# Softplus finished on the scalar engine in the spread and half stages, with the overflow clamp replaced by summed exponentials that feed the fallback flag

A Trainium2 kernel in raw Bass, reviewed for correctness before it was run.

## The reference

~~~python
import numpy as np
import jax
import jax.numpy as jnp
def _softmax(x, axis=-1):
    return jax.nn.softmax(x, axis=axis)
def _gelu(x):
    return jax.nn.gelu(x, approximate=True)
def _silu(x):
    return jax.nn.silu(x)
def _sigmoid(x):
    return jax.nn.sigmoid(x)
def _layernorm(x, axis=-1, eps=1e-05):
    m = jnp.mean(x, axis=axis, keepdims=True)
    v = jnp.var(x, axis=axis, keepdims=True)
    return (x - m) / jnp.sqrt(v + eps)
def _scatter_add(tgt, idx, src, axis=0):
    return tgt.at[idx].add(src)
def _segment_sum(src, seg, n):
    return jax.ops.segment_sum(src, seg, n)
kernel_name = 'mk_gnn_resnorm_d2_gnn_r8_538fb1'
def setup_inputs(seed: int=0):
    np.random.seed(seed)
    _w = jnp.asarray
    def _rec_inputs():
        import jax
        import jax.numpy as jnp
        _gk = jax.random.key(seed)
        x = -0.0005121 + 1.001 * jax.random.normal(jax.random.fold_in(_gk, 1), (6250, 64), jnp.float32)
        _s = jax.random.randint(jax.random.fold_in(_gk, 2), (100000,), 0, 6250, jnp.int32)
        _d = jax.random.randint(jax.random.fold_in(_gk, 3), (100000,), 0, 6250, jnp.int32)
        _loop = jnp.arange(6250, dtype=jnp.int32)
        src = jnp.concatenate([_s, _d, _loop])
        dst = jnp.concatenate([_d, _s, _loop])
        _o = jnp.argsort(dst, stable=True)
        src = src[_o]
        dst = dst[_o]
        edge_attr_64 = -5.3897e-05 + 0.999841 * jax.random.normal(jax.random.fold_in(_gk, 11), (206250, 64), jnp.float32)
        return (x, src, dst, edge_attr_64)
    x, src, dst, edge_attr_64 = _rec_inputs()
    def _L0_gnn_setup():
        import jax, jax.numpy as jnp
        import numpy as np
        N_NODES = 6250
        N_EDGES = 50000
        DIM = 64
        HEADS = 4
        BN_EPS = 1e-05
        def glorot(key, shape, fan_in, fan_out):
            std = np.sqrt(6.0 / (fan_in + fan_out))
            return jax.random.uniform(key, shape, jnp.float32, -std, std)
        def segment_softmax(a, seg, num_segments):
            m = jax.ops.segment_max(a, seg, num_segments=num_segments)
            e = jnp.exp(a - m[seg])
            s = jax.ops.segment_sum(e, seg, num_segments=num_segments)
            return e / (s[seg] + 1e-16)
        key = jax.random.key(seed)
        ks = jax.random.split(key, 6)
        x = jax.random.normal(ks[0], (N_NODES, DIM), jnp.float32)
        edge_attr = jax.random.normal(ks[1], (N_EDGES, DIM), jnp.float32)
        edge_index = jax.random.randint(ks[2], (2, N_EDGES), 0, N_NODES, jnp.int64)
        W = glorot(ks[3], (2 * DIM, HEADS * DIM), 2 * DIM, HEADS * DIM)
        att = glorot(ks[4], (1, HEADS, 2 * DIM), 2 * DIM, 1)
        bias = jnp.zeros((DIM,), jnp.float32)
        bn_gamma = jnp.ones((HEADS,), jnp.float32)
        bn_beta = jnp.zeros((HEADS,), jnp.float32)
        return {'x': x, 'edge_attr': edge_attr, 'W': W, 'att': att, 'bias': bias, 'bn_gamma': bn_gamma, 'bn_beta': bn_beta, 'edge_index': edge_index}
    _L0_gnn_all = _L0_gnn_setup()
    _L0_gnn_in = {k: v for k, v in _L0_gnn_all.items() if k in ('W', 'att', 'bias', 'bn_gamma', 'bn_beta')}
    del _L0_gnn_all
    def _L1_gnn_setup():
        import jax, jax.numpy as jnp
        import numpy as np
        N_NODES = 12500
        def gcn_conv(x, src, dst, W, b):
            n = x.shape[0]
            h = x @ W
            ones = jnp.ones(src.shape[0], dtype=x.dtype)
            deg = jax.ops.segment_sum(ones, dst, num_segments=n)
            dinv = jnp.where(deg > 0, jax.lax.rsqrt(deg), 0.0)
            norm = dinv[src] * dinv[dst]
            msgs = h[src] * norm[:, None]
            out = jax.ops.segment_sum(msgs, dst, num_segments=n)
            return out + b
        key = jax.random.key(seed)
        ks = jax.random.split(key, 4)
        d = 64
        n_edges = 156250
        x = jax.random.normal(ks[0], (N_NODES, d), dtype=jnp.float32)
        edge_index = jax.random.randint(ks[1], (2, n_edges), 0, N_NODES, dtype=jnp.int64)
        W1 = jax.random.normal(ks[2], (d, d), dtype=jnp.float32) / np.sqrt(d)
        b1 = jnp.zeros((d,), dtype=jnp.float32)
        W2 = jax.random.normal(ks[3], (d, d), dtype=jnp.float32) / np.sqrt(d)
        b2 = jnp.zeros((d,), dtype=jnp.float32)
        return {'x': x, 'edge_index': edge_index, 'W1': W1, 'b1': b1, 'W2': W2, 'b2': b2}
    _L1_gnn_all = _L1_gnn_setup()
    _L1_gnn_in = {k: v for k, v in _L1_gnn_all.items() if k in ('W1', 'b1', 'W2', 'b2')}
    del _L1_gnn_all
    return {'x': x, 'src': src, 'dst': dst, 'edge_attr_64': edge_attr_64, 'L0_gnn_W': _L0_gnn_in['W'], 'L0_gnn_att': _L0_gnn_in['att'], 'L0_gnn_bias': _L0_gnn_in['bias'], 'L0_gnn_bn_gamma': _L0_gnn_in['bn_gamma'], 'L0_gnn_bn_beta': _L0_gnn_in['bn_beta'], 'L1_gnn_W1': _L1_gnn_in['W1'], 'L1_gnn_b1': _L1_gnn_in['b1'], 'L1_gnn_W2': _L1_gnn_in['W2'], 'L1_gnn_b2': _L1_gnn_in['b2']}
def reference(x, src, dst, edge_attr_64, L0_gnn_W, L0_gnn_att, L0_gnn_bias, L0_gnn_bn_gamma, L0_gnn_bn_beta, L1_gnn_W1, L1_gnn_b1, L1_gnn_W2, L1_gnn_b2):
    import jax
    import jax.numpy as jnp
    def _L0_gnn_ref(x, edge_attr, W, att, bias, bn_gamma, bn_beta, edge_index):
        import jax, jax.numpy as jnp
        import numpy as np
        N_NODES = 6250
        N_EDGES = 50000
        DIM = 64
        HEADS = 4
        BN_EPS = 1e-05
        def glorot(key, shape, fan_in, fan_out):
            std = np.sqrt(6.0 / (fan_in + fan_out))
            return jax.random.uniform(key, shape, jnp.float32, -std, std)
        def segment_softmax(a, seg, num_segments):
            m = jax.ops.segment_max(a, seg, num_segments=num_segments)
            e = jnp.exp(a - m[seg])
            s = jax.ops.segment_sum(e, seg, num_segments=num_segments)
            return e / (s[seg] + 1e-16)
        act = jax.nn.softplus
        i, j = (edge_index[0], edge_index[1])
        x_i = x[i]
        x_j = x[j]
        out_i = act(jnp.concatenate([x_i, edge_attr], -1) @ W).reshape(-1, HEADS, DIM)
        out_j = act(jnp.concatenate([x_j, edge_attr], -1) @ W).reshape(-1, HEADS, DIM)
        alpha = act((jnp.concatenate([out_i, out_j], -1) * att).sum(-1))
        mu = alpha.mean(0)
        var = alpha.var(0)
        alpha = (alpha - mu) * jax.lax.rsqrt(var + BN_EPS) * bn_gamma + bn_beta
        alpha = act(alpha)
        alpha = segment_softmax(alpha, i, N_NODES)
        msg = out_j * alpha[:, :, None]
        aggr = jax.ops.segment_sum(msg, i, num_segments=N_NODES)
        out = aggr.mean(1) + bias
        return out
    def _L1_gnn_ref(x, edge_index, W1, b1, W2, b2):
        import jax, jax.numpy as jnp
        import numpy as np
        N_NODES = 12500
        def gcn_conv(x, src, dst, W, b):
            n = x.shape[0]
            h = x @ W
            ones = jnp.ones(src.shape[0], dtype=x.dtype)
            deg = jax.ops.segment_sum(ones, dst, num_segments=n)
            dinv = jnp.where(deg > 0, jax.lax.rsqrt(deg), 0.0)
            norm = dinv[src] * dinv[dst]
            msgs = h[src] * norm[:, None]
            out = jax.ops.segment_sum(msgs, dst, num_segments=n)
            return out + b
        n = x.shape[0]
        loop = jnp.arange(n, dtype=edge_index.dtype)
        src = jnp.concatenate([edge_index[0], loop])
        dst = jnp.concatenate([edge_index[1], loop])
        h = gcn_conv(x, src, dst, W1, b1)
        h = gcn_conv(h, src, dst, W2, b2)
        return jax.nn.relu(h)
    edge_index = jnp.stack([src, dst])
    x = _layernorm(x + _L0_gnn_ref(x, edge_attr_64, L0_gnn_W, L0_gnn_att, L0_gnn_bias, L0_gnn_bn_gamma, L0_gnn_bn_beta, edge_index), axis=-1)
    x = _layernorm(x + _L1_gnn_ref(x, edge_index, L1_gnn_W1, L1_gnn_b1, L1_gnn_W2, L1_gnn_b2), axis=-1)
    return x
_drawn_inputs = setup_inputs
def setup_inputs(seed=0):
    import zlib
    import numpy as np
    out = dict(_drawn_inputs(seed))
    spreads = {'L0_gnn_bias': (0.0, 0.1),
     'L0_gnn_bn_gamma': (1.0, 0.6),
     'L0_gnn_bn_beta': (0.0, 0.8),
     'L1_gnn_b1': (0.0, 0.1),
     'L1_gnn_b2': (0.0, 0.1)}
    factors = {}
    for name, (base, spread) in spreads.items():
        noise = np.random.default_rng([zlib.crc32(name.encode()), seed]).standard_normal(out[name].shape)
        drawn = base * np.exp(spread * noise) if base else spread * noise
        out[name] = jnp.asarray(drawn.astype(out[name].dtype))
    for name, factor in factors.items():
        out[name] = (out[name] * factor).astype(out[name].dtype)
    return out
~~~

## The kernel before

This version passed the check below.

Parts that the change does not touch are left out, as marked.

~~~python
import concourse.bass as bass
from concourse import mybir
from contextlib import ExitStack
fp32 = mybir.dt.float32
bf16 = mybir.dt.bfloat16
i32 = mybir.dt.int32
ALU = mybir.AluOpType
ACT = mybir.ActivationFunctionType
AX = mybir.AxisListType
P = 128
D = 64
H = 4
C = H * D
K = 8
UT = 2
BU = 6
PRE = 3
BC = 7
GD = 8
GB = P // GD
GT = 3
WIN = 42
PARTS = 3
RW = C + D + 2
NR_BUF = 4
GQ = GB // NR_BUF
CODE = 1024
EXACT = 256
RANGE = 60.0
fp16 = mybir.dt.float16
CAP_SP = 20.0
BN_EPS = 1e-5
LN_EPS = 1e-5
class Sizes:
    def __init__(self, nodes, edges):
        self.N, self.E = nodes, edges
        self.NB = -(-nodes // (P * BC)) * BC
        self.HB = self.NB + 1
        self.NG = 2 * -(-edges // (2 * P * K))
        self.rem = edges - (self.NG - 1) * P * K
        assert self.rem > 0 and self.rem < P * K and self.rem % K
# ... lines 42 to 100 left out
def gnn_kernel(nc, x, src, dst, ea, W, att, bias, gamma, beta, W1, b1, W2, b2, out):
    z = Sizes(x.shape[0], src.shape[0])
    NB, HB = z.NB, z.HB
# ... lines 104 to 109 left out
    def sb(ctx, name, shape, dt):
        return ctx.enter_context(nc.sbuf_tensor(own(name), shape, dt))
    def ps(ctx, name, shape, dt):
        return ctx.enter_context(nc.psum_tensor(own(name), shape, dt))
    def sem(ctx, name):
# ... lines 115 to 117 left out
        stages[ctx].append(nc.alloc_semaphore(own(name)))
# ... lines 119 to 122 left out
    with top:
        m = {"x_in": x}
        m["rows"] = [nc.dram_tensor(f"rows{h}", (P * n, RW), fp32).ap() for h, n in enumerate(z.TTR)]
        m["rows_d"] = nc.dram_tensor("rows_d", (P * z.TTD, 2), fp32).ap()
        m["ptab"] = nc.dram_tensor("ptab", (HB * P * PARTS, C), bf16).ap()
        m["dlow"] = nc.dram_tensor("dlow", (P, z.NG * K), bf16).ap()
        m["blk"] = nc.dram_tensor("blk", (3, P * z.UC), i32).ap()
        m["pairs"] = nc.dram_tensor("pairs", (z.NG * P * K + GT * P, 2), fp32).ap()
        m["start"] = nc.dram_tensor("start", (1, z.NR), i32).ap()
        m["adj"] = nc.dram_tensor("adj", (NB, P, NB * P), bf16).ap()
        m["gtab"] = [nc.dram_tensor(f"gtab{n}", (NB * P, D), fp32).ap() for n in range(2)]
# ... lines 134 to 139 left out
        m["tri"] = sb(top, "tri", [P, P], bf16)
        m["onesb"] = sb(top, "onesb", [P, P], bf16)
        m["onesf"] = sb(top, "onesf", [P, P], fp32)
        m["W2d"] = sb(top, "W2d", [P, C], fp32)
        m["blkS"] = sb(top, "blkS", [1, 2, max(z.NU, z.NUD)], i32)
        m["base"] = sb(top, "base", [P, 3, HB], fp32)
        m["deg"] = sb(top, "deg", [P, NB], fp32)
        m["dinv"] = sb(top, "dinv", [P, NB], fp32)
        m["bad"] = sb(top, "bad", [P, 1], fp32)
        m["flag"] = sb(top, "flag", [1, 2], i32)
        m["xn"] = sb(top, "xn", [P, NB, D], fp32)
        m["hi_dst"] = sb(top, "hi_dst", [P, z.NG * K], bf16)
        m["lo"] = sb(top, "lo", [P, z.NG * K], fp32)
        m["src"] = sb(top, "src", [P, z.NG * K], i32)
        with ExitStack() as lists:
            m["ioc"] = sb(lists, "ioc", [P, z.GC], fp16)
            m["hi_src"] = sb(lists, "hi_src", [P, z.NG * K], bf16)
            m["nlo"] = sb(lists, "nlo", [P, z.NG * K], fp32)
            m["dst"] = sb(lists, "dst", [P, z.NG * K], i32)
            m["codes"] = sb(lists, "codes", [P, z.NR], fp32)
            m["wsc"] = sb(lists, "wsc", [P, z.NG], fp32)
            m["lastu"] = sb(lists, "lastu", [1, 2, HB], i32)
            m["startS"] = sb(lists, "startS", [1, z.NR], i32)
            key_stage(nc, z, m, sb, ps, sem, x, src, dst)
            table_stage(nc, z, m, sb, ps, sem, W)
            spread_stage(nc, z, m, sb, ps, sem, ea)
        degree_stage(nc, z, m, sb, ps, sem)
        with ExitStack() as edge:
            m["nloA"] = sb(edge, "nloA", [P, z.TT], fp32)
            m["alpha"] = sb(edge, "alpha", [P, z.TT, H], fp32)
            m["top"] = sb(edge, "top", [P, H], fp32)
            with nc.If(nc.values_load(m["flag"][0:1, 0:1], min_val=0, max_val=1)):
                edge_stage(nc, z, m, sb, ps, sem, att, W)
                sort_stage(nc, z, m, sb, ps, sem)
                degree_stage(nc, z, m, sb, ps, sem)
            with nc.Else():
                half_stage(nc, z, m, sb, ps, sem, att)
            softmax_stage(nc, z, m, sb, ps, sem, gamma, beta)
            with nc.If(nc.values_load(m["flag"][0:1, 1:2], min_val=0, max_val=1)):
                node_max_stage(nc, z, m, sb, ps, sem)
            weight_stage(nc, z, m, sb, ps, sem)
            m["acc"] = sb(edge, "acc", [P, HB, C + H], fp32)
            message_stage(nc, z, m, sb, ps, sem)
            node_stage(nc, z, m, sb, ps, sem, bias)
        with ExitStack() as conv:
            m["hn"] = sb(conv, "hn", [P, NB, D], fp32)
# ... lines 186 to 197 left out
def key_stage(nc, z, m, sb, ps, sem, x, src, dst):
    NB, HB, NG, T = z.NB, z.HB, z.NG, z.NG * K
    with ExitStack() as ctx:
# ... lines 201 to 341 left out
        def _(eng):
# ... lines 343 to 431 left out
            for n in range(3):
                eng.tensor_reduce(cnt[:, n, :], psc[n][:, 0:K * HB].rearrange("p (k h) -> p h k", h=HB),
                                  AX.X, ALU.add).then_inc(v, c.up() and 1)
            eng.tensor_copy(cnt8[:, :], psq[0:GB, 0:HB]).then_inc(group_counts, 1)
            eng.wait_ge(v, c.n)
            eng.tensor_tensor_scan(first[:, :], m["onesf"][:, 0:HB], cnt[:, 2, :], 0.0, ALU.mult,
                                   ALU.add).then_inc(v, c.up() and 1)
            eng.wait_ge(group_counts, 1)
            eng.tensor_reduce(full8[:, :], cnt8[:, 0:NB], AX.X, ALU.max).then_inc(v, c.up() and 1)
            eng.wait_ge(v, c.n)
            eng.tensor_scalar(full8[:, :], full8[:, :], float(GT * P), None, ALU.is_gt).then_inc(v, c.up() and 1)
            eng.tensor_tensor(first[:, :], first[:, :], cnt[:, 2, :], ALU.subtract).then_inc(v, c.up() and 1)
            eng.wait_ge(v, c.n)
            eng.tensor_tensor(m["bad"][0:GB, :], m["bad"][0:GB, :], full8[:, :], ALU.add).then_inc(v, c.up() and 1)
            eng.wait_ge(within, 1)
            eng.tensor_tensor(st8[:, :], psw[0:GB, 0:NB], first[0:GB, 0:NB], ALU.add).then_inc(starts_ready, 1)
# ... lines 448 to 475 left out
            for n in range(3):
                eng.tensor_reduce(blkf[:, n, :], cmp[:, n, :, :], AX.X, ALU.add).then_inc(v, c.up() and 1)
            eng.wait_ge(v, c.n)
            eng.tensor_scalar(blki[:, :, :], blkf[:, :, :], float(NB), None, ALU.min).then_inc(blk_ready, 1)
        @block.tensor
        def _(eng):
# ... lines 482 to 512 left out
def spread_stage(nc, z, m, sb, ps, sem, ea):
    NB, HB, NG = z.NB, z.HB, z.NG
    PW = PARTS * WIN
    LO, DST = C + D, C + D + 1
    with ExitStack() as ctx:
# ... lines 518 to 541 left out
        ea_in = [sem(ctx, f"ea_in{j}") for j in range(2)]
        ea_kept = sem(ctx, "ea_kept")
        sent = [sem(ctx, f"sent{s}") for s in range(NR_BUF)]
        low_in = [sem(ctx, f"low_in{j}") for j in range(2)]
        win_in = [sem(ctx, f"win_in{j}") for j in range(2)]
        pair_in, cols_made, built, copied = ([sem(ctx, f"{n}{q}") for q in range(GQ)] for n in (
            "pair_in", "cols_made", "built", "copied"))
        oh_ready, ohT_made, ranked, summed, idx_ready, turned_ready, evacuated = (sem(ctx, n) for n in (
            "oh_ready", "ohT_made", "ranked", "summed", "idx_ready", "turned_ready", "evacuated"))
        pre_ready, exp_done, ln_done, out_ready = ([sem(ctx, f"{n}S{h}") for h in range(2)] for n in (
            "pre_ready", "exp_done", "ln_done", "out_ready"))
        code_ready = sem(ctx, "code_ready")
        deg_ready = sem(ctx, "deg_ready")
        stored = [sem(ctx, f"adj_stored{u}") for u in range(2)]
        block = ctx.enter_context(nc.Block())
        full, tail = z.rem // K, z.rem % K
        ea_g = ea[0:(NG - 1) * P * K, :].rearrange("(g p k) d -> g p k d", p=P, k=K)
        last = ea[(NG - 1) * P * K:z.E, :]
        low_g = m["dlow"].rearrange("p t -> (p t)").rearrange("(g o e) -> g o e", o=1, e=P * K)
        def step(b, s):
            return NR_BUF * b + s
        def later(b, s, d):
# ... lines 564 to 584 left out
        def _(eng):
            def load_ea(b, s):
                t = step(b, s)
                j = s % 2
                wait(eng, turned_ready, t - 1)
                wait(eng, ea_kept, t - 1)
                to = eaS[j][:, :, :]
                if isinstance(t, int) and t == NG - 1:
# ... lines 593 to 606 left out
            def load_window(b, s):
                j = s % 2
                t = step(b, s)
                d = eng.value_load(m["dst"][0:1, span(t * K, 1)], min_val=0, max_val=z.N - 1)
                wait(eng, pre_ready[1], t - 1)
                eng.dma_start(win[j][0:PW, :], m["ptab"][bass.ds(d * PARTS, PW), :]).then_inc(win_in[j], 16)
            def load_pairs(b, s, q):
# ... lines 614 to 645 left out
        def _(eng):
            def scatter(b, s, h=1):
                t = step(b, s)
                eng.wait_ge(ea_kept, t + 1)
                eng.wait_ge(idx_ready, t + 1)
                for o in out_ready:
                    eng.wait_ge(o, t + 1)
                eng.sem_inc(begun, 1)
                for k in range(K):
                    eng.indirect_dma_start(
                        out=m["rows"][h], out_offset=bass.IndirectOffsetOnAxis(ap=idx[s][:, k:k + 1], axis=0),
                        in_=rows[s][:, k, :], in_offset=None).then_inc(sent[s], 16)
            def blocks(b, h):
                for s in range(NR_BUF):
# ... lines 660 to 665 left out
        def _(eng):
# ... lines 667 to 675 left out
            def windows(b, s):
                j = s % 2
                t = step(b, s)
                eng.wait_ge(low_in[j], (turns(b, s) + 1) * 16)
                wait(eng, pre_ready[1], t - 1)
                eng.tensor_scalar(ohT[j][0:PW, :, :].rearrange("p l k -> p (l k)"), low[j][0:PW, :],
                                  m["wsc"][0:PW, span(t, 1)], None, ALU.is_equal).then_inc(ohT_made, 1)
# ... lines 683 to 701 left out
                                  psr[:, K * HB:(K + 1) * HB], ALU.add).then_inc(summed, 1)
                own(eng.tensor_tensor(ranks[:, :, :], ranks[:, :, :], oh[j][:, 0:K, :], ALU.mult), 1)
                own(eng.tensor_reduce(posf[:, :], ranks[:, :, :], AX.X, ALU.add), 2)
                own(eng.tensor_copy(posi[:, :], posf[:, :]), 3)
                eng.tensor_scalar(lane[:, :], posi[:, :], P - 1, None, ALU.bitwise_and).then_inc(v, count.up() and 1)
                own(eng.tensor_scalar(tile[:, :], posi[:, :], 7, None, ALU.arith_shift_right), 4)
                assert count.n == steps
                eng.scalar_tensor_tensor(idx[s][:, :], lane[:, :], float(z.TTR[h]), tile[:, :], ALU.mult, ALU.add)\
                   .then_inc(idx_ready, 1)
            def guard(b, s, h):
                t = step(b, s)
                eng.wait_ge(ln_done[h], t + 1)
                for q in range(2):
                    ins = eng.scalar_tensor_tensor(
                        rows[s][:, 4 * h + q:4 * h + q + 3:2, 0:C],
                        lg[h][:, q, :].rearrange("p (a c) -> p a c", c=C), CAP_SP,
                        pre[h][:, q, :].rearrange("p (a c) -> p a c", c=C), ALU.min, ALU.max)
                ins.then_inc(out_ready[h], 1)
            def codes(b, s, q):
                t = step(b, s)
                r = q % 2
                eng.wait_ge(pair_in[q], (t + 1) * 16)
                o, c = before(t, q, 2, GQ)
                wait(eng, built[o], c)
                eng.tensor_scalar(code[r][:, :], pair[q][:, :, 1], m["codes"][:, span(t * GQ + q, 1)], None,
                                  ALU.subtract).then_inc(code_ready, 1)
            def column(b, s, q, k):
# ... lines 729 to 741 left out
            def body(b, s, h=1):
# ... lines 743 to 749 left out
                        else:
                            codes(b, s, 2)
                rank(b, s, h, between)
                if dense(b):
                    for k in range(GT):
                        column(b, s, 2, k)
                if exists(*nxt):
                    hots(*nxt)
                    windows(*nxt)
                guard(b, s, 0)
                if dense(b):
                    adj(b, s, 3)
                guard(b, s, 1)
                if dense(nxt[0]):
                    adj(*nxt, 0)
            def blocks(b, h):
                for s in range(NR_BUF):
                    body(b, s, h)
            for j in range(2):
                eng.memset(oh[j][:, K, :], 0.0).then_inc(cleared, 1)
            hots(0, 0)
            windows(0, 0)
# ... lines 772 to 775 left out
        def _(eng):
# ... lines 777 to 783 left out
                        eng.wait_ge(stored[u], (b - u) * 8)
                    wait(eng, deg_ready, b - 1)
                eng.wait_ge(built[q], t + 1)
                eng.activation(cnts[u][:, :, GQ * s + q, :], psa[r][:, 0:z.GC].rearrange("p (t d) -> p t d", d=GD),
                               ACT.Copy).then_inc(copied[q], 1)
            def softplus(b, s, h):
                t = step(b, s)
                eng.wait_ge(pre_ready[h], t + 1)
                wait(eng, out_ready[h], t)
                eng.activation(lg[h][:, :, :], pre[h][:, :, :], ACT.Exp).then_inc(exp_done[h], 1)
                eng.wait_ge(exp_done[h], t + 1)
                eng.activation(lg[h][:, :, :], lg[h][:, :, :], ACT.Ln, bias=1.0).then_inc(ln_done[h], 1)
            def evacuate(b, s):
                t = step(b, s)
                eng.wait_ge(turned_ready, t + 1)
                wait(eng, pre_ready[1], t - 1)
                eng.activation(eaT[s % 2][:, :, :], turned[:, :, :], ACT.Copy).then_inc(evacuated, 1)
                wait(eng, sent[s], b * 16 * K)
                eng.wait_ge(ea_in[s % 2], ea_landed(b, s))
                eng.activation(rows[s][:, :, C:C + D], eaS[s % 2][:, :, :], ACT.Copy).then_inc(ea_kept, 1)
            def body(b, s, u=None):
                nxt = later(b, s, 1)
# ... lines 806 to 813 left out
                if u is not None:
                    keep(b, s, 2, u)
                    keep(b, s, 3, u)
                    if s == NR_BUF - 1:
                        for q in range(GQ):
                            eng.wait_ge(copied[q], step(b, s) + 1)
                        to = m["adj"][b] if isinstance(b, int) else m["adj"][bass.ds(b, 1)].rearrange("o p c -> (o p) c")
                        eng.dma_start(to, cnts[u][:, :, :, :].rearrange("p s g d -> p (s g d)")).then_inc(stored[u], 16)
# ... lines 822 to 836 left out
        def _(eng):
# ... lines 838 to 859 left out
                for d in range(1, K + 1):
                    mm = eng.matmul(psr[:, d * HB:(K + 1) * HB], m["onesb"][:, :],
                                    oh[j][:, 0:K + 1 - d, :].rearrange("p k h -> p (k h)"),
                                    start=False, stop=(d == K), skip_group_check=True)
                mm.then_inc(ranked, 1)
            def product(b, s, h):
                j = s % 2
                t = step(b, s)
                eng.wait_ge(evacuated, t + 1)
                wait(eng, out_ready[h], t)
                for a in range(2):
                    for q in range(2):
                        eng.matmul(pre[h][:, q, a * C:(a + 1) * C], eaT[j][q * D:(q + 1) * D, 2 * h + a, :],
                                   m["W2d"][q * D:(q + 1) * D, :], start=(a == 0), stop=False, skip_group_check=True)
                eng.wait_ge(ohT_made, t + 1)
                eng.wait_ge(win_in[j], (turns(b, s) + 1) * 16)
                for a in range(2):
                    for q in range(2):
                        mm = eng.matmul(pre[h][:, q, a * C:(a + 1) * C], ohT[j][0:PW, :, 4 * h + 2 * a + q],
                                        win[j][0:PW, :], start=False, stop=True, skip_group_check=True)
                mm.then_inc(pre_ready[h], 1)
            def adj(b, s, q):
                t = step(b, s)
# ... lines 883 to 919 left out
def sort_stage(nc, z, m, sb, ps, sem):
    HB, NG, T = z.HB, z.NG, z.NG * K
    n_sort = NG // 2
    with ExitStack() as ctx:
# ... lines 924 to 952 left out
        def _(eng):
# ... lines 954 to 956 left out
            def scatter(i):
                for j in range(2):
                    eng.wait_ge(idx_ready[j], i + 1)
                    eng.sem_inc(begun, 1)
                    for k in range(K):
                        eng.indirect_dma_start(
                            out=m["rows_d"], out_offset=bass.IndirectOffsetOnAxis(ap=idx[j][:, k:k + 1], axis=0),
                            in_=rows[j][:, k, :], in_offset=None).then_inc(sent[j], 16)
            rounds(eng, n_sort, scatter)
            for j in range(2):
                eng.wait_ge(sent[j], n_sort * 16 * K)
        @block.vector
        def _(eng):
# ... lines 970 to 981 left out
            def rank(i, j):
                g = (2 * i + j) * K
                step = Count()
                def own(ins):
                    ins.then_inc(v, step.up() and 1)
                    eng.wait_ge(v, (i * 2 + j) * steps + step.n)
                wait(eng, sent[j], i * 16 * K)
                eng.tensor_copy(rows[j][:, :, 0].bitcast(i32), m["src"][:, span(g, K)])
# ... lines 990 to 1107 left out
def table_stage(nc, z, m, sb, ps, sem, W):
    HB = z.HB
    with ExitStack() as ctx:
# ... lines 1111 to 1160 left out
        def set_up(block):
            fills = [(h, t) for h in range(2) for t in range(z.groups[h] * K, z.TTH[h], 5 * UT)]
            @block.gpsimd
            def _(eng):
# ... lines 1165 to 1170 left out
                for h, t in fills:
                    n = min(5 * UT, z.TTH[h] - t)
                    eng.dma_start(rows[h][:, t:t + n, :], fill[:, 0:n, :]).then_inc(filled, 16)
                eng.wait_ge(filled, 16 * (1 + len(fills)))
                for h in range(2):
                    for b in range(HB):
                        u = eng.value_load(m["lastu"][0:1, h, b:b + 1], min_val=0, max_val=z.NUH[h] + HB - 1)
                        eng.dma_start(rows[h][:, bass.ds(u * UT, UT), :], fill[:, 0:UT, :]).then_inc(filled, 16)
                eng.wait_ge(filled, 16 * (1 + len(fills) + 2 * HB))
        chunk_transform(nc, z, ctx, sb, ps, sem, m, "tab", m["xn"], Wsb[0:D, :], w_dma, C, finish, each, set_up)
def half_stage(nc, z, m, sb, ps, sem, att):
    HB, NU = z.HB, z.NU
    n_it = NU // BU
    with ExitStack() as ctx:
# ... lines 1185 to 1191 left out
        attb = sb(ctx, "attb", [P, 2, H, D], fp32)
        junk = [sb(ctx, f"junk{q}", [P, UT * H, 2, D], bf16) for q in range(2)]
        sums = sb(ctx, "sums", [P, BU * UT * H], fp32)
        turned = [ps(ctx, f"turned{q}", [P, 512], fp32) for q in range(2)]
        psx = [t[:, 0:P] for t in turned]
        pso = [t[:, UT * P:UT * P + UT * P // 2].bitcast(bf16) for t in turned]
        pre = [ps(ctx, f"pre{q}", [P, UT, 2 * C], fp32) for q in range(PRE)]
        def sems(name, n=BU):
            return [sem(ctx, f"{name}{j}") for j in range(n)]
        row_in, ea_kept, one_ready, x_turned, o_turned, x_evac, o_evac, pre_ready, exp_done, ln_done, \
            sp_ready, sp_read = (sems(s) for s in (
                "row_in", "ea_kept", "one_ready", "x_turned", "o_turned", "x_evac", "o_evac",
                "pre_ready", "exp_done", "ln_done", "sp_ready", "sp_read"))
        att_in = sem(ctx, "att_in")
        parts_in = sem(ctx, "parts_in")
        keeping = sem(ctx, "keeping")
        kept = sem(ctx, "sums_kept")
        block = ctx.enter_context(nc.Block())
        rows = [r.rearrange("(p t) c -> p t c", p=P) for r in m["rows"]]
        def tiles(i, j, h):
            h = int(i >= z.its[0]) if isinstance(i, int) else h
            return rows[h][:, span(((i - h * z.its[0]) * BU + j) * UT, UT)]
# ... lines 1214 to 1216 left out
        def _(eng):
# ... lines 1218 to 1222 left out
            def body(i, h):
                for j in range(BU):
                    wait(eng, sp_read[j], i)
                    eng.dma_start(buf[j][:, :, 0, :], tiles(i, j, h)).then_inc(row_in[j], 16)
            paired_parts(eng, z.its, body)
        @block.gpsimd
        def _(eng):
            def body(i, h):
                for j in range(BU):
                    o, c = before(i, j, 2, BU)
                    eng.wait_ge(row_in[j], (i + 1) * 16)
                    wait(eng, x_turned[o], c)
                    eng.sem_inc(keeping, 1)
                    eng.tensor_copy(eaC[j % 2][:, :, :], buf[j][:, :, 0, C:C + D]).then_inc(ea_kept[j], 1)
            paired_parts(eng, z.its, body)
        @block.vector
        def _(eng):
            def places(i, j):
                q = j % PRE
                o, c = before(i, j, PRE, BU)
                eng.wait_ge(row_in[j], (i + 1) * 16)
                wait(eng, o_turned[o], c)
                for k in range(UT):
                    ins = eng.tensor_scalar(one[q][:, k, :], m["io128b"][:, :], buf[j][:, k, 0, C + D:C + D + 1], 0.0,
                                            ALU.add, ALU.is_equal)
                ins.then_inc(one_ready[j], 1)
                eng.tensor_copy(m["nloA"][:, span((i * BU + j) * UT, UT)], buf[j][:, :, 0, C + D])
            def finish(i, j):
                q = j % 2
                eng.wait_ge(ln_done[j], i + 1)
                eng.scalar_tensor_tensor(buf[j][:, :, 1, 0:C], lg[j % PRE][:, :, :], CAP_SP,
                                         pre[j % PRE][:, :, 0:C], ALU.min, ALU.max).then_inc(sp_ready[j], 1)
                eng.wait_ge(sp_ready[j], i + 1)
                if j == 0:
                    wait(eng, kept, i)
                for k in range(UT):
                    for h in range(H):
                        n = (j * UT + k) * H + h
                        ins = eng.tensor_tensor_reduce(junk[q][:, k * H + h, :, :],
                                                       buf[j][:, k, :, h * D:(h + 1) * D],
                                                       attb[:, :, h, :], 1.0, 0.0, ALU.mult, ALU.add,
                                                       sums[:, n:n + 1])
                ins.then_inc(sp_read[j], 1)
            def body(i, h):
                for j in range(BU):
                    if not (last(i) and j + PRE >= BU):
                        places(*seg(i, j + PRE, BU))
                    finish(i, j)
                eng.wait_ge(sp_read[BU - 1], i + 1)
                w = BU * UT
                eng.tensor_copy(m["alpha"][:, span(i * w, w), :],
# ... lines 1274 to 1279 left out
        def _(eng):
            def evacuate(i, j):
                q = j % 2
                o, c = before(i, j, 2, BU)
                wait(eng, pre_ready[o], c)
                eng.wait_ge(x_turned[j], i + 1)
                eng.activation(eaT[q][:, :], psx[q], ACT.Copy).then_inc(x_evac[j], 1)
                eng.activation(oneT[q][:, :], pso[q], ACT.Copy).then_inc(o_evac[j], 1)
            def softplus(i, j):
                q = j % PRE
                o, c = before(i, j, PRE, BU)
                eng.wait_ge(pre_ready[j], i + 1)
                wait(eng, sp_ready[o], c)
                eng.activation(lg[q][:, :, :], pre[q][:, :, 0:C], ACT.Exp).then_inc(exp_done[j], 1)
                eng.wait_ge(exp_done[j], i + 1)
                eng.activation(lg[q][:, :, :], lg[q][:, :, :], ACT.Ln, bias=1.0).then_inc(ln_done[j], 1)
            def body(i, h):
                for j in range(BU):
                    if not (last(i) and j + 2 >= BU):
                        evacuate(*seg(i, j + 2, BU))
                    if not (last(i) and j + 1 >= BU):
                        softplus(*seg(i, j + 1, BU))
            eng.preload_act_table_set("natural_log_exp_and_others")
            evacuate(0, 0)
            evacuate(0, 1)
# ... lines 1305 to 1307 left out
        def _(eng):
            def turn(i, j):
                q = j % 2
                o, c = before(i, j, 2, BU)
                eng.wait_ge(one_ready[j], i + 1)
                wait(eng, o_evac[o], c)
                for k in range(UT):
                    mm = eng.transpose(pso[q][:, k * P:(k + 1) * P], one[j % PRE][:, k, :], m["identb"][:, :])
                mm.then_inc(o_turned[j], 1)
                eng.wait_ge(ea_kept[j], i + 1)
                eng.transpose(psx[q], eaC[q][:, :, :].rearrange("p k d -> p (k d)"), m["ident"][:, :]).then_inc(x_turned[j], 1)
            def product(i, j, b):
                q = j % 2
                o, c = before(i, j, PRE, BU)
                eng.wait_ge(x_evac[j], i + 1)
                wait(eng, sp_ready[o], c)
                for k in range(UT):
                    eng.matmul(pre[j % PRE][:, k, 0:C], eaT[q][k * D:(k + 1) * D, :], m["W2d"][k * D:(k + 1) * D, :],
                               start=True, stop=False, skip_group_check=True)
                eng.wait_ge(o_evac[j], i + 1)
                for k in range(UT):
                    for n in range(PARTS):
                        mm = eng.matmul(pre[j % PRE][:, k, 0:C], oneT[q][:, k * P:(k + 1) * P],
                                        P3[:, bass.ds(b, 1), n, :].rearrange("p o c -> p (o c)"), start=False,
                                        stop=(n == PARTS - 1), skip_group_check=True)
                mm.then_inc(pre_ready[j], 1)
            def body(i, h):
                for j in range(BU):
# ... lines 1336 to 1342 left out
def edge_stage(nc, z, m, sb, ps, sem, att, W):
    HB, NU = z.HB, z.NU
    n_it = NU // BU
    with ExitStack() as ctx:
# ... lines 1347 to 1361 left out
        pre = [ps(ctx, f"pre{q}", [P, UT, 2, C], fp32) for q in range(PRE)]
        def sems(name, n=BU):
            return [sem(ctx, f"{name}{j}") for j in range(n)]
        row_in, got, lo_kept, one_ready, x_turned, o_turned, x_evac, o_evac, pre_ready, exp_done, ln_done, \
# ... lines 1366 to 1382 left out
        def _(eng):
# ... lines 1384 to 1389 left out
            def load(i, j, h):
                wait(eng, x_turned[j], i)
                wait(eng, lo_kept[j], i)
                eng.dma_start(buf[j][:, :, D:2 * D + 2], tiles(i, j, h)[:, :, C:RW]).then_inc(row_in[j], 16)
            def store(i, j, h):
                q = j % 2
                eng.wait_ge(sp_ready[j], i + 1)
                eng.sem_inc(storing, 1)
                eng.dma_start(tiles(i, j, h)[:, :, 0:C],
# ... lines 1399 to 1410 left out
        def _(eng):
            def gather(i, h):
                for j in range(BU):
                    eng.wait_ge(row_in[j], (i + 1) * 16)
                    eng.sem_inc(begun, 1)
                    for k in range(UT):
                        eng.indirect_dma_start(
                            out=buf[j][:, k, 0:D], out_offset=None, in_=m["x_in"],
                            in_offset=bass.IndirectOffsetOnAxis(
                                ap=buf[j][:, k, 2 * D + 1:2 * D + 2].bitcast(i32), axis=0)).then_inc(got[j], 16)
            paired_parts(eng, z.its, gather)
        @block.vector
        def _(eng):
            def places(i, j):
                q = j % PRE
                o, c = before(i, j, PRE, BU)
                eng.wait_ge(row_in[j], (i + 1) * 16)
                wait(eng, o_turned[o], c)
                eng.tensor_scalar(one[q][:, 0, :], m["io128b"][:, :], buf[j][:, 0, 2 * D:2 * D + 1], 0.0,
                                  ALU.add, ALU.is_equal).then_inc(one_ready[j], 1)
                eng.tensor_copy(m["nloA"][:, span((i * BU + j) * UT, UT)], buf[j][:, :, 2 * D]).then_inc(lo_kept[j], 1)
            def finish(i, j):
                q = j % 2
                o, c = before(i, j, 2, BU)
                eng.wait_ge(ln_done[j], i + 1)
                wait(eng, stored[o], c * 16)
                wait(eng, sp_read[o], c)
                eng.scalar_tensor_tensor(sp[q][:, :, :, :, :].rearrange("p k s h d -> p (k s h d)"),
                                         lg[j % PRE][:, :], CAP_SP,
                                         pre[j % PRE][:, :, :, :].rearrange("p k s c -> p (k s c)"),
                                         ALU.min, ALU.max).then_inc(sp_ready[j], 1)
                eng.wait_ge(sp_ready[j], i + 1)
                if j == 0:
                    wait(eng, kept, i)
# ... lines 1445 to 1553 left out
def softmax_stage(nc, z, m, sb, ps, sem, gamma, beta):
    TT = z.TT
    A = m["alpha"]
# ... lines 1557 to 1658 left out
def node_max_stage(nc, z, m, sb, ps, sem):
    A = m["alpha"]
# ... lines 1661 to 1742 left out
def weight_stage(nc, z, m, sb, ps, sem):
    A = m["alpha"]
# ... lines 1745 to 1761 left out
def message_stage(nc, z, m, sb, ps, sem):
    n_it = z.NU // BU
    with ExitStack() as ctx:
        oj = [sb(ctx, f"oj{j}", [P, UT, H, D], fp32) for j in range(BU)]
        ND = BU
# ... lines 1767 to 1794 left out
        def _(eng):
# ... lines 1796 to 1800 left out
            def body(i, h):
                for j in range(BU):
                    if not (last(i) and j + 1 >= BU):
                        away(*seg(i, j + 1, BU))
                    eng.wait_ge(dist_ready, i * BU + j + 1)
                    near(eng, one[j % ND][:, :, :], dist[j % ND]).then_inc(one_ready[j], 1)
                    eng.copy(msg[j % ND][:, :, C:C + H], m["alpha"][:, span((i * BU + j) * UT, UT), :])\
                       .then_inc(weights_ready[j], 1)
# ... lines 1809 to 1838 left out
        def _(eng):
            def sums(i, h):
                for j in range(BU):
                    q = j % ND
                    eng.wait_ge(one_ready[j], i + 1)
                    eng.wait_ge(oj_used[j], i + 1)
                    eng.wait_ge(weights_ready[j], i + 1)
# ... lines 1846 to 1878 left out
def node_stage(nc, z, m, sb, ps, sem, bias):
    NB = z.NB
    acc = m["acc"]
    with ExitStack() as ctx:
# ... lines 1883 to 1889 left out
        def _(eng):
            eng.dma_start(bb[:, :], bias.rearrange("(o d) -> o d", o=1).to_broadcast([P, D])).then_inc(bias_in, 16)
        @block.scalar
        def _(eng):
# ... lines 1894 to 1917 left out
                              ALU.mult).then_inc(finished, 1)
        def w_dma(eng, w_in):
            eng.dma_start(wsb[:, :], w).then_inc(w_in, 16)
        chunk_transform(nc, z, ctx, sb, ps, sem, m, f"tr{n}", source, wsb[:, :], w_dma, D, finish)
def degree_stage(nc, z, m, sb, ps, sem):
    with ExitStack() as ctx:
        tt = sb(ctx, "dtt", [P, z.NB], fp32)
        many = sb(ctx, "many", [P, z.NB], fp32)
        most = sb(ctx, "most", [P, 1], fp32)
        psb = ps(ctx, "psb", [P, 512], fp32)
        v, ready, root = sem(ctx, "v_deg"), sem(ctx, "deg_plus"), sem(ctx, "deg_root")
        bad_ready, bad_sum = sem(ctx, "bad_ready"), sem(ctx, "bad_sum")
        block = ctx.enter_context(nc.Block())
        @block.scalar
        def _(eng):
            eng.wait_ge(ready, 1)
            eng.activation(m["dinv"][:, :], m["deg"][:, :], ACT.Sqrt).then_inc(root, 1)
        @block.tensor
        def _(eng):
            eng.wait_ge(bad_ready, 1)
            eng.matmul(psb[:, 0:1], m["onesf"][:, :], m["bad"][:, :], start=True, stop=True).then_inc(bad_sum, 1)
        @block.vector
        def _(eng):
            c = Count()
            def done(ins):
                ins.then_inc(v, c.up() and 1)
                eng.wait_ge(v, c.n)
            done(eng.tensor_scalar(many[:, :], m["deg"][:, :], float(EXACT), None, ALU.is_ge))
            done(eng.tensor_reduce(most[:, :], many[:, :], AX.X, ALU.max))
            eng.tensor_tensor(m["bad"][:, :], m["bad"][:, :], most[:, :], ALU.add).then_inc(bad_ready, 1)
            eng.tensor_scalar(m["deg"][:, :], m["deg"][:, :], 1.0, None, ALU.add).then_inc(ready, 1)
            eng.wait_ge(root, 1)
            done(eng.reciprocal(m["dinv"][:, :], m["dinv"][:, :]))
            newton_rsqrt(eng, v, c, m["deg"][:, :], m["dinv"][:, :], tt[:, :])
            eng.wait_ge(bad_sum, 1)
            eng.tensor_scalar(m["flag"][0:1, 0:1], psb[0:1, 0:1], 0.0, None, ALU.is_gt)
def dense_stage(nc, z, m, sb, ps, sem, n):
    NB, NS = z.NB, BC
    with ExitStack() as ctx:
# ... lines 1957 to 2003 left out
def gather_stage(nc, z, m, sb, ps, sem, n):
    n_it = z.NUD // BU
    with ExitStack() as ctx:
# ... lines 2007 to 2012 left out
        NS = 2 * BU
# ... lines 2014 to 2096 left out
def close_stage(nc, z, m, sb, ps, sem, n, b, out):
    NB = z.NB
# ... lines 2099 to 2135 left out
_INS = ['x', 'src', 'dst', 'edge_attr_64', 'L0_gnn_W', 'L0_gnn_att', 'L0_gnn_bias', 'L0_gnn_bn_gamma',
        'L0_gnn_bn_beta', 'L1_gnn_W1', 'L1_gnn_b1', 'L1_gnn_W2', 'L1_gnn_b2']
def kernel(**inputs):
# ... lines 2139 to 2144 left out
    for name in _INS:
        a = _np.ascontiguousarray(inputs[name])
        arrays[f"in_{name}_dram"] = a
        args.append(nc.dram_tensor(f"in_{name}_dram", a.shape, _mybir.dt.from_np(a.dtype), kind="ExternalInput").ap())
    shape = inputs['x'].shape
    args.append(nc.dram_tensor("out_0_dram", shape, _mybir.dt.float32, kind="ExternalOutput").ap())
# ... lines 2151 to 2154 left out
~~~

## The change

The change takes the per-element clamp out of softplus. ScalarE writes `Ln(1 + Exp(x))` straight into the row tiles, so VectorE no longer makes a min/max pass over every block. Each `Exp` also writes its per-partition sum into a column of `m["exps"]`, and `degree_stage` compares the largest sum with `EXP_CAP` and adds the result to `m["bad"]`. The half stage therefore runs unconditionally before the flag is read, and the guarded `edge_stage` redoes the work if any sum was too large.

~~~diff
--- before.py
+++ after.py
@@ -28,8 +28,9 @@
 EXACT = 256
 RANGE = 60.0
 fp16 = mybir.dt.float16
 CAP_SP = 20.0
+EXP_CAP = 4.0e8
 BN_EPS = 1e-5
 LN_EPS = 1e-5
 class Sizes:
     def __init__(self, nodes, edges):
@@ -145,8 +146,9 @@
         m["base"] = sb(top, "base", [P, 3, HB], fp32)
         m["deg"] = sb(top, "deg", [P, NB], fp32)
         m["dinv"] = sb(top, "dinv", [P, NB], fp32)
         m["bad"] = sb(top, "bad", [P, 1], fp32)
+        m["exps"] = sb(top, "exps", [P, 2 * z.NG + z.NU], fp32)
         m["flag"] = sb(top, "flag", [1, 2], i32)
         m["xn"] = sb(top, "xn", [P, NB, D], fp32)
         m["hi_dst"] = sb(top, "hi_dst", [P, z.NG * K], bf16)
         m["lo"] = sb(top, "lo", [P, z.NG * K], fp32)
@@ -162,19 +164,18 @@
             m["startS"] = sb(lists, "startS", [1, z.NR], i32)
             key_stage(nc, z, m, sb, ps, sem, x, src, dst)
             table_stage(nc, z, m, sb, ps, sem, W)
             spread_stage(nc, z, m, sb, ps, sem, ea)
-        degree_stage(nc, z, m, sb, ps, sem)
         with ExitStack() as edge:
             m["nloA"] = sb(edge, "nloA", [P, z.TT], fp32)
             m["alpha"] = sb(edge, "alpha", [P, z.TT, H], fp32)
             m["top"] = sb(edge, "top", [P, H], fp32)
+            half_stage(nc, z, m, sb, ps, sem, att)
+            degree_stage(nc, z, m, sb, ps, sem)
             with nc.If(nc.values_load(m["flag"][0:1, 0:1], min_val=0, max_val=1)):
                 edge_stage(nc, z, m, sb, ps, sem, att, W)
                 sort_stage(nc, z, m, sb, ps, sem)
                 degree_stage(nc, z, m, sb, ps, sem)
-            with nc.Else():
-                half_stage(nc, z, m, sb, ps, sem, att)
             softmax_stage(nc, z, m, sb, ps, sem, gamma, beta)
             with nc.If(nc.values_load(m["flag"][0:1, 1:2], min_val=0, max_val=1)):
                 node_max_stage(nc, z, m, sb, ps, sem)
             weight_stage(nc, z, m, sb, ps, sem)
@@ -547,10 +548,10 @@
         pair_in, cols_made, built, copied = ([sem(ctx, f"{n}{q}") for q in range(GQ)] for n in (
             "pair_in", "cols_made", "built", "copied"))
         oh_ready, ohT_made, ranked, summed, idx_ready, turned_ready, evacuated = (sem(ctx, n) for n in (
             "oh_ready", "ohT_made", "ranked", "summed", "idx_ready", "turned_ready", "evacuated"))
-        pre_ready, exp_done, ln_done, out_ready = ([sem(ctx, f"{n}S{h}") for h in range(2)] for n in (
-            "pre_ready", "exp_done", "ln_done", "out_ready"))
+        pre_ready, exp_done, out_ready = ([sem(ctx, f"{n}S{h}") for h in range(2)] for n in (
+            "pre_ready", "exp_done", "out_ready"))
         code_ready = sem(ctx, "code_ready")
         deg_ready = sem(ctx, "deg_ready")
         stored = [sem(ctx, f"adj_stored{u}") for u in range(2)]
         block = ctx.enter_context(nc.Block())
@@ -707,17 +708,8 @@
                 own(eng.tensor_scalar(tile[:, :], posi[:, :], 7, None, ALU.arith_shift_right), 4)
                 assert count.n == steps
                 eng.scalar_tensor_tensor(idx[s][:, :], lane[:, :], float(z.TTR[h]), tile[:, :], ALU.mult, ALU.add)\
                    .then_inc(idx_ready, 1)
-            def guard(b, s, h):
-                t = step(b, s)
-                eng.wait_ge(ln_done[h], t + 1)
-                for q in range(2):
-                    ins = eng.scalar_tensor_tensor(
-                        rows[s][:, 4 * h + q:4 * h + q + 3:2, 0:C],
-                        lg[h][:, q, :].rearrange("p (a c) -> p a c", c=C), CAP_SP,
-                        pre[h][:, q, :].rearrange("p (a c) -> p a c", c=C), ALU.min, ALU.max)
-                ins.then_inc(out_ready[h], 1)
             def codes(b, s, q):
                 t = step(b, s)
                 r = q % 2
                 eng.wait_ge(pair_in[q], (t + 1) * 16)
@@ -755,12 +747,10 @@
                         column(b, s, 2, k)
                 if exists(*nxt):
                     hots(*nxt)
                     windows(*nxt)
-                guard(b, s, 0)
                 if dense(b):
                     adj(b, s, 3)
-                guard(b, s, 1)
                 if dense(nxt[0]):
                     adj(*nxt, 0)
             def blocks(b, h):
                 for s in range(NR_BUF):
@@ -789,11 +779,14 @@
             def softplus(b, s, h):
                 t = step(b, s)
                 eng.wait_ge(pre_ready[h], t + 1)
                 wait(eng, out_ready[h], t)
-                eng.activation(lg[h][:, :, :], pre[h][:, :, :], ACT.Exp).then_inc(exp_done[h], 1)
+                eng.activation(lg[h][:, :, :], pre[h][:, :, :], ACT.Exp,
+                               accum_out=m["exps"][:, span(2 * t + h, 1)]).then_inc(exp_done[h], 1)
                 eng.wait_ge(exp_done[h], t + 1)
-                eng.activation(lg[h][:, :, :], lg[h][:, :, :], ACT.Ln, bias=1.0).then_inc(ln_done[h], 1)
+                eng.activation(rows[s][:, 4 * h:4 * h + 4, 0:C].rearrange("p (a q) c -> p q a c", q=2),
+                               lg[h][:, :, :].rearrange("p q (a c) -> p q a c", c=C), ACT.Ln,
+                               bias=1.0).then_inc(out_ready[h], 1)
             def evacuate(b, s):
                 t = step(b, s)
                 eng.wait_ge(turned_ready, t + 1)
                 wait(eng, pre_ready[1], t - 1)
@@ -865,9 +858,9 @@
             def product(b, s, h):
                 j = s % 2
                 t = step(b, s)
                 eng.wait_ge(evacuated, t + 1)
-                wait(eng, out_ready[h], t)
+                wait(eng, exp_done[h], t)
                 for a in range(2):
                     for q in range(2):
                         eng.matmul(pre[h][:, q, a * C:(a + 1) * C], eaT[j][q * D:(q + 1) * D, 2 * h + a, :],
                                    m["W2d"][q * D:(q + 1) * D, :], start=(a == 0), stop=False, skip_group_check=True)
@@ -1197,12 +1190,12 @@
         pso = [t[:, UT * P:UT * P + UT * P // 2].bitcast(bf16) for t in turned]
         pre = [ps(ctx, f"pre{q}", [P, UT, 2 * C], fp32) for q in range(PRE)]
         def sems(name, n=BU):
             return [sem(ctx, f"{name}{j}") for j in range(n)]
-        row_in, ea_kept, one_ready, x_turned, o_turned, x_evac, o_evac, pre_ready, exp_done, ln_done, \
-            sp_ready, sp_read = (sems(s) for s in (
+        row_in, ea_kept, one_ready, x_turned, o_turned, x_evac, o_evac, pre_ready, exp_done, sp_ready, \
+            sp_read = (sems(s) for s in (
                 "row_in", "ea_kept", "one_ready", "x_turned", "o_turned", "x_evac", "o_evac",
-                "pre_ready", "exp_done", "ln_done", "sp_ready", "sp_read"))
+                "pre_ready", "exp_done", "sp_ready", "sp_read"))
         att_in = sem(ctx, "att_in")
         parts_in = sem(ctx, "parts_in")
         keeping = sem(ctx, "keeping")
         kept = sem(ctx, "sums_kept")
@@ -1248,11 +1241,8 @@
                 ins.then_inc(one_ready[j], 1)
                 eng.tensor_copy(m["nloA"][:, span((i * BU + j) * UT, UT)], buf[j][:, :, 0, C + D])
             def finish(i, j):
                 q = j % 2
-                eng.wait_ge(ln_done[j], i + 1)
-                eng.scalar_tensor_tensor(buf[j][:, :, 1, 0:C], lg[j % PRE][:, :, :], CAP_SP,
-                                         pre[j % PRE][:, :, 0:C], ALU.min, ALU.max).then_inc(sp_ready[j], 1)
                 eng.wait_ge(sp_ready[j], i + 1)
                 if j == 0:
                     wait(eng, kept, i)
                 for k in range(UT):
@@ -1289,11 +1279,13 @@
                 q = j % PRE
                 o, c = before(i, j, PRE, BU)
                 eng.wait_ge(pre_ready[j], i + 1)
                 wait(eng, sp_ready[o], c)
-                eng.activation(lg[q][:, :, :], pre[q][:, :, 0:C], ACT.Exp).then_inc(exp_done[j], 1)
+                eng.activation(lg[q][:, :, :], pre[q][:, :, 0:C], ACT.Exp,
+                               accum_out=m["exps"][:, span(2 * z.NG + i * BU + j, 1)]).then_inc(exp_done[j], 1)
                 eng.wait_ge(exp_done[j], i + 1)
-                eng.activation(lg[q][:, :, :], lg[q][:, :, :], ACT.Ln, bias=1.0).then_inc(ln_done[j], 1)
+                wait(eng, sp_read[j], i)
+                eng.activation(buf[j][:, :, 1, 0:C], lg[q][:, :, :], ACT.Ln, bias=1.0).then_inc(sp_ready[j], 1)
             def body(i, h):
                 for j in range(BU):
                     if not (last(i) and j + 2 >= BU):
                         evacuate(*seg(i, j + 2, BU))
@@ -1319,9 +1311,9 @@
             def product(i, j, b):
                 q = j % 2
                 o, c = before(i, j, PRE, BU)
                 eng.wait_ge(x_evac[j], i + 1)
-                wait(eng, sp_ready[o], c)
+                wait(eng, exp_done[o], c)
                 for k in range(UT):
                     eng.matmul(pre[j % PRE][:, k, 0:C], eaT[q][k * D:(k + 1) * D, :], m["W2d"][k * D:(k + 1) * D, :],
                                start=True, stop=False, skip_group_check=True)
                 eng.wait_ge(o_evac[j], i + 1)
@@ -1923,8 +1915,9 @@
     with ExitStack() as ctx:
         tt = sb(ctx, "dtt", [P, z.NB], fp32)
         many = sb(ctx, "many", [P, z.NB], fp32)
         most = sb(ctx, "most", [P, 1], fp32)
+        peak = sb(ctx, "peak", [P, 1], fp32)
         psb = ps(ctx, "psb", [P, 512], fp32)
         v, ready, root = sem(ctx, "v_deg"), sem(ctx, "deg_plus"), sem(ctx, "deg_root")
         bad_ready, bad_sum = sem(ctx, "bad_ready"), sem(ctx, "bad_sum")
         block = ctx.enter_context(nc.Block())
@@ -1943,9 +1936,12 @@
                 ins.then_inc(v, c.up() and 1)
                 eng.wait_ge(v, c.n)
             done(eng.tensor_scalar(many[:, :], m["deg"][:, :], float(EXACT), None, ALU.is_ge))
             done(eng.tensor_reduce(most[:, :], many[:, :], AX.X, ALU.max))
-            eng.tensor_tensor(m["bad"][:, :], m["bad"][:, :], most[:, :], ALU.add).then_inc(bad_ready, 1)
+            done(eng.tensor_tensor(m["bad"][:, :], m["bad"][:, :], most[:, :], ALU.add))
+            done(eng.tensor_reduce(peak[:, :], m["exps"][:, :], AX.X, ALU.max))
+            done(eng.tensor_scalar(peak[:, :], peak[:, :], EXP_CAP, None, ALU.is_gt))
+            eng.tensor_tensor(m["bad"][:, :], m["bad"][:, :], peak[:, :], ALU.add).then_inc(bad_ready, 1)
             eng.tensor_scalar(m["deg"][:, :], m["deg"][:, :], 1.0, None, ALU.add).then_inc(ready, 1)
             eng.wait_ge(root, 1)
             done(eng.reciprocal(m["dinv"][:, :], m["dinv"][:, :]))
             newton_rsqrt(eng, v, c, m["deg"][:, :], m["dinv"][:, :], tt[:, :])
~~~

## The check

The check is the build for the chip, then a run in the instruction-level simulator with its race detector on. The run must end, and the outputs must be finite and agree with the reference within bounds. The ways it can end:

A. it passes
B. a data race: two accesses to the same memory (SBUF, PSUM or DRAM) that nothing orders, a PSUM bank conflict among them
C. a semaphore race: a wait that different increments can meet, or an increment or clear that is not ordered with a wait and can change what the wait sees
D. deadlock or hang: instructions wait on each other for ever, whether the build finds the cycle, the simulator stops, or the run times out
E. NaN or inf turns up in an output or on the way
F. wrong values: finite, but they differ from the reference by more than the check allows
G. a read of memory that was never written or still holds another tile's data, or an access out of bounds
H. the build refuses the kernel: no space, an operand or instruction that the hardware rules do not allow, or a check of the builder such as low-precision accumulation
I. the chip stops the program with an error

## The review, before the run

**Spread stage, `pre[h]`.** The only remaining reader is `Exp` on ScalarE. PE overwrites the tile after `wait(eng, exp_done[h], t)`, so the read from step t-1 is complete. This is safe, and no VectorE access to these banks remains.

**Spread stage, `lg[h]`.** ScalarE both writes and reads it. `Exp` follows `wait(eng, out_ready[h], t)`, and `out_ready` is now raised by the previous `Ln`. `Ln` follows `wait_ge(exp_done[h], t + 1)`. Both directions are closed.

**Spread stage, `rows[s]` columns 0:C.** The writer moves from VectorE to ScalarE, which needs the old scatter of this slot to be finished.
- `evacuate(b, s)` contains `wait(eng, sent[s], b * 16 * K)`. It must precede `softplus(b, s, h)` in ScalarE order, because `pre_ready` depends on `evacuated`.
- The wait asks for the full total of eight DMAs per step, so partial increments cannot satisfy it.
- `scatter` still waits for both `out_ready` semaphores at t+1, one increment per step each.

**Layout.** The old slice `4 * h + q:4 * h + q + 3:2` put (q, a) at row 4h+2a+q. The new `"p (a q) c -> p q a c"` gives the same row. It has three free dimensions, which looks encodable for an ACTIVATE.

**VectorE running further ahead.** Removing `guard` also removes VectorE's wait on `ln_done`.
- `windows` still has its own `pre_ready[1]` wait, and `codes` still waits on `pair_in` and `built`.
- `rank` overwrites `idx[s]`, which the scatter reads. It needs its own `sent[s]` wait, as `sort_stage`'s `rank` has. Those lines are not shown, so an ordering formerly carried by `guard` is a residual doubt.

**Half stage.**
- `pre[j % PRE]` is protected by `exp_done[o]`, and `lg[q]` by `sp_ready[o]`.
- `buf[j][:, :, 1, 0:C]` is written by ScalarE after `wait(eng, sp_read[j], i)`, so the reductions of trip i-1 are done.
- VectorE reads after `sp_ready[j] >= i + 1`. All of these semaphores rise once per (i, j).
- The new `sp_read` wait looks six steps back. The old wait three steps back on VectorE's own `sp_ready` already implied it, so no cycle is added.

**Coverage of `exps`.** For 206250 edges NG = 202, so columns 2t+h fill 0..403. The half stage fills `2 * z.NG + i * BU + j`, which is NU columns, the same units that fill `nloA`. No column stays unwritten. The reader, `degree_stage`, runs in a later block.

**Degree stage order.** `half_stage` uses neither `deg` nor `dinv`, so moving `degree_stage` after it is harmless. The addition of `most` to `bad` and the two steps on `peak` each go through `done`. `bad_ready` hangs on the last addition, which is what PE waits for.

**Numerics.** Pre-activations have a standard deviation near 0.8, so `Exp` stays around 100 at most. Sums of 1024 or 512 terms are in the thousands, far below 4e8. The flag stays 0 and `Ln(1 + e)` equals the former clamped value. Padding rows were already consumed finitely.

**Space (least trusted place).** `exps` is about (404 + 912) × 4 = 5.3 KB per partition, held for the whole kernel. The half stage is the tight one:
- persistent tiles, about 47 KB with `exps`;
- `nloA` and `alpha`, about 36.5 KB;
- `P3`, 50 × 3 × 256 × 2 = 76.8 KB;
- `buf`, 6 × 5152 = 31 KB;
- the rest, about 17 KB.

The total is near 208 thousand bytes. The Trainium skill's SBUF page gives about 208 KiB usable, or 212992 bytes. It fits by roughly 5 KB on these estimates, with several declarations not shown. The accumulator output at a loop-dependent column is a second, smaller build question.

Chances: A 0.70, B 0.08, C 0.02, D 0.02, E 0.02, F 0.03, G 0.02, H 0.10, I 0.01.

Forecast: A

## The result

The version failed with a data race.

~~~text
RaceCondition: Single-core race (core 0)
WRITE(junk0) without proper synchronization with prior op WRITE(junk0) which is DVE instruction #8795, but this WRITE is only synchronized with DVE instructions through #8793.
Prior Instruction I-11073 : DVE TENSOR_TENSOR_REDUCE wait:S[sp_ready0]>=1 out=[dt.bfloat16@junk0_set:[[1024, 128], [1, 128]], dt.float32@sums_set:[[48, 128], [1, 1]]] in=[dt.float32@bufh0_set:[[1288, 128], [322, 2], [1, 64]], dt.float32@attb_set:[[512, 128], [256, 2], [1, 64]], 0, 1] isa_opcode=175 verify=True op_name=TENSOR_TENSOR_REDUCE rd1_en=True subdim=0 shape=CustomDveShape.STT imm2=0.0 row=1 perf_max=0 stateful=False 
Current Instruction I-11101 : DVE TENSOR_TENSOR_REDUCE wait:S[sp_ready2]>=1 out=[dt.bfloat16@junk0_set:[[1024, 128], [1, 128]], dt.float32@sums_set+16:[[48, 128], [1, 1]]] in=[dt.float32@bufh2_set:[[1288, 128], [322, 2], [1, 64]], dt.float32@attb_set:[[512, 128], [256, 2], [1, 64]], 0, 1] isa_opcode=175 verify=True op_name=TENSOR_TENSOR_REDUCE rd1_en=True subdim=0 shape=CustomDveShape.STT imm2=0.0 row=1 perf_max=0 stateful=False 
~~~

## The repair

A later version passed the same check. Against the failing version:

~~~diff
--- before.py
+++ after.py
@@ -1236,19 +1236,21 @@
                 eng.wait_ge(row_in[j], (i + 1) * 16)
                 wait(eng, o_turned[o], c)
                 for k in range(UT):
                     ins = eng.tensor_scalar(one[q][:, k, :], m["io128b"][:, :], buf[j][:, k, 0, C + D:C + D + 1], 0.0,
                                             ALU.add, ALU.is_equal)
                 ins.then_inc(one_ready[j], 1)
                 eng.tensor_copy(m["nloA"][:, span((i * BU + j) * UT, UT)], buf[j][:, :, 0, C + D])
             def finish(i, j):
                 q = j % 2
+                o, c = before(i, j, 2, BU)
                 eng.wait_ge(sp_ready[j], i + 1)
+                wait(eng, sp_read[o], c)
                 if j == 0:
                     wait(eng, kept, i)
                 for k in range(UT):
                     for h in range(H):
                         n = (j * UT + k) * H + h
                         ins = eng.tensor_tensor_reduce(junk[q][:, k * H + h, :, :],
                                                        buf[j][:, k, :, h * D:(h + 1) * D],
                                                        attb[:, :, h, :], 1.0, 0.0, ALU.mult, ALU.add,
                                                        sums[:, n:n + 1])
~~~

## Why

The fault is in `half_stage`, in `finish` on VectorE, and it concerns the scratch tiles `junk[0]` and `junk[1]`. `finish(i, j)` picks `q = j % 2` and writes `junk[q][:, k * H + h, :, :]` in eight `tensor_tensor_reduce` instructions. The eight slots differ within one call, and the same slots are written again at j + 2.

Before the change, `finish` contained two things in this order. A VectorE `scalar_tensor_tensor` ended in `.then_inc(sp_ready[j], 1)`, and then came `eng.wait_ge(sp_ready[j], i + 1)`. VectorE was therefore waiting on its own completion. That instruction stands after every earlier reduction in VectorE's program, so the wait also showed the reductions of `finish(i, j - 2)` to be complete.

The change deletes that instruction and lets ScalarE's `Ln` raise `sp_ready[j]`. The wait line reads the same, but it now reports ScalarE's progress. It says nothing about the last VectorE reductions.

The message can be counted out.
- The current instruction writes `sums_set+16` under `sp_ready2>=1`. With `n = (j * UT + k) * H + h`, 16 is j = 2, k = 0, h = 0, and the wait value 1 is i = 0.
- The prior instruction writes column 0 under `sp_ready0>=1`, which is j = 0, k = 0, h = 0 of the same trip. Both write slot 0 of `junk0`.
- In VectorE's body, `places(0, 3)` stands directly before `finish(0, 0)`. The first reduction is #8795. The `tensor_copy` into `nloA` is then #8794, and the second `tensor_scalar` of `places(0, 3)`, which raises `one_ready[3]`, is #8793.
- #8793 is what `sp_ready[2]` can prove. ScalarE's body runs `evacuate(0, 3)` before `softplus(0, 2)`. `evacuate(0, 3)` waits for `x_turned[3]`, which PE raises in `turn(0, 3)` after its wait on `one_ready[3]`.

So the chain through ScalarE and PE ends at #8793, two instructions short of the earlier write. This is the first reuse of a `junk` slot in the stage, because j = 1 uses `junk1`. The reuse from one trip to the next was still ordered by `eng.wait_ge(sp_read[BU - 1], i + 1)` at the end of the body.

The repair adds `o, c = before(i, j, 2, BU)` and `wait(eng, sp_read[o], c)`. `sp_read[o]` rises on the last reduction of `finish` two steps earlier, on VectorE itself, and the earlier reductions of that call precede it on the same engine. The wait therefore proves that all eight older writes are complete before the slots are written again. Both added lines are needed, since the first only computes the second's operands. The wait sits between the two conflicting writes on real hardware semaphores, so it restores the order and does not hide the report. `edge_stage` has the same pair of lines in its own `finish`.

Nothing else differs in the repaired version. The `accum_out` columns, the `EXP_CAP` comparison, the new stage order and the spread stage all stood unchanged in the version that passed.

The report shows only the first violation. Since that one wait was enough to pass, the run of the repaired version gives no sign of another. The bodies of `before` and `wait` and some of the stage's lines are left out. Their meaning is taken from use, and the count to #8793 agrees with it.

## On a chip

Probably no harm: both writes come from VectorE, whose queue the Trainium skill's TensorE page describes as strict FIFO, and no printed line reads `junk`, only the accumulator columns in `sums`. The skill's Vector engine page does warn that the pipeline drain does not make a same-engine read-after-write safe between two consecutive instructions with no semaphore, but nothing shown measures two unsynchronised writes.

## The review in hindsight

The half-stage check says "VectorE reads after `sp_ready[j] >= i + 1`" and stops at `pre`, `lg` and `buf`. It assumed that an unchanged wait line still ordered everything it used to order. `junk` is never mentioned, although its two-tile declaration, `q = j % 2` and the writes into `junk[q]` are all printed.

The review came close twice. For the spread stage it noted that removing `guard` also removes a wait from VectorE. For the half stage it called the old semaphore "VectorE's own `sp_ready`", but used that only to rule out a cycle. Asking which VectorE instruction still proves `finish(0, 0)` complete before `finish(0, 2)` writes `junk[0]` would have led, in the printed lines, to `one_ready[3]` and no further; the order of PE's body is left out. The printed `edge_stage` shows the missing wait, `wait(eng, sp_read[o], c)`.

B was given 0.08, and the least trust went to SBUF space, which turned out not to fail.

## What to carry to other kernels

When an instruction moves from one engine to another and takes its semaphore along, a wait on that semaphore in the old engine stops being a wait on that engine's own completion. List every buffer the old engine writes more than once, scratch outputs included, and find the semaphore that now orders each reuse. The race detector counts two unsynchronised writes by VectorE as a race, even to a tile that no printed line reads. On VectorE, rotating scratch over n tiles needs, at each reuse, a wait or an explicit drain that proves the use n steps back complete.
